# A change to a kernel

A Trainium2 kernel in raw Bass. Each change is traced through the code before it is run; then its result is given, and at the end why.

## The inputs

From the reference program:

~~~python
kernel_name = 'mk_gnn_resnorm_d1_gnn_r32_0fced4'
_drawn_inputs = setup_inputs
def setup_inputs(seed: int=0):
    np.random.seed(seed)
    _w = jnp.asarray
    def _rec_inputs():
        import jax
        import jax.numpy as jnp
        _gk = jax.random.key(seed)
        x = -6.415e-05 + 1 * jax.random.normal(jax.random.fold_in(_gk, 1), (625, 512), jnp.float32)
        _s = jax.random.randint(jax.random.fold_in(_gk, 2), (10000,), 0, 625, jnp.int32)
        _d = jax.random.randint(jax.random.fold_in(_gk, 3), (10000,), 0, 625, jnp.int32)
        _loop = jnp.arange(625, dtype=jnp.int32)
        src = jnp.concatenate([_s, _d, _loop])
        dst = jnp.concatenate([_d, _s, _loop])
        _o = jnp.argsort(dst, stable=True)
        src = src[_o]
        dst = dst[_o]
        edge_type_8 = jax.random.randint(jax.random.fold_in(_gk, 12), (20625,), 0, 8, jnp.int32)
        return (x, src, dst, edge_type_8)
    x, src, dst, edge_type_8 = _rec_inputs()
    def _L0_gnn_setup():
        import jax, jax.numpy as jnp
        import numpy as np
        N = 625
        E = 5000
        D = 512
        R = 8
        key = jax.random.key(seed)
        ks = jax.random.split(key, 8)
        inp = {'input': jax.random.normal(ks[0], (N, D), dtype=jnp.float32), 'heads': jax.random.randint(ks[1], (E,), 0, N), 'tails': jax.random.randint(ks[2], (E,), 0, N), 'rel': jax.random.randint(ks[3], (E,), 0, R), 'W_self': jax.random.normal(ks[4], (D, D), dtype=jnp.float32) * 0.03, 'b_self': jnp.zeros((D,), dtype=jnp.float32), 'W_rel': jax.random.normal(ks[5], (2 * R, D, D), dtype=jnp.float32) * 0.03, 'b_rel': jnp.zeros((2 * R, D), dtype=jnp.float32)}
        return inp
    _L0_gnn_all = _L0_gnn_setup()
    _L0_gnn_in = {k: v for k, v in _L0_gnn_all.items() if k in ('W_self', 'b_self', 'W_rel', 'b_rel')}
    del _L0_gnn_all
    return {'x': x, 'src': src, 'dst': dst, 'edge_type_8': edge_type_8, 'L0_gnn_W_self': _L0_gnn_in['W_self'], 'L0_gnn_b_self': _L0_gnn_in['b_self'], 'L0_gnn_W_rel': _L0_gnn_in['W_rel'], 'L0_gnn_b_rel': _L0_gnn_in['b_rel']}
def setup_inputs(seed=0):
    import zlib
    import numpy as np
    out = dict(_drawn_inputs(seed))
    spreads = {'L0_gnn_b_self': (0.0, 0.379), 'L0_gnn_b_rel': (0.0, 0.1)}
    factors = {}
    for name, (base, spread) in spreads.items():
        noise = np.random.default_rng([zlib.crc32(name.encode()), seed]).standard_normal(out[name].shape)
        drawn = base * np.exp(spread * noise) if base else spread * noise
        out[name] = jnp.asarray(drawn.astype(out[name].dtype))
    for name, factor in factors.items():
        out[name] = (out[name] * factor).astype(out[name].dtype)
    return out
~~~

## The kernel

This version passes the check below. Parts that the changes do not touch are left out, as marked.

~~~python
import concourse.bass as bass
from concourse import mybir
from contextlib import ExitStack
N = 625
D = 512
R = 8
E = 20625
P = 128
NB = (N + P - 1) // P
NP = NB * P
KD = D // P
LASTP = N - (NB - 1) * P
# ... lines 13 to 22 stand in the diff
CAP = CAP_T * P
BUCKETS = R * NB * TS
COLS = BUCKETS * HALVES
# ... lines 26 to 35 stand in the diff
W_SCALE = 32.0
H_SCALE = X_SCALE * W_SCALE
EPS = 1e-5
# ... lines 39 to 42 left out
def build(nc, x, xt, src, dst, et, w_self, b_self, w, b, out):
    f32, f16, i32 = mybir.dt.float32, mybir.dt.float16, mybir.dt.int32
# ... lines 45 to 47 left out
    ds = bass.ds
    key_row = nc.dram_tensor("key_row", (CHUNKS, EP, CH_T), f16, kind="Internal").ap()
    ctx = ExitStack()
    with ctx:
        def sb(name, shape, dt):
            return ctx.enter_context(nc.sbuf_tensor(name, shape, dt))
        def sem(name):
            return ctx.enter_context(nc.semaphore(name))
        Hb = sb("Hb", [P, SLOTS, NB, 2, D], f16)
# ... lines 57 to 75 stand in the diff
        whl = sb("whl", [P, 2, 2, KD * D], f16)
# ... lines 77 to 84 stand in the diff
        ei = sb("ei", [EP, ET], i32)
# ... lines 86 to 97 stand in the diff
        thresholds = sb("thresholds", [1, MAX_ROUNDS], f32)
        ident = sb("ident", [P, P], f16)
        ident_f = sb("ident_f", [P, P], f32)
        ones = sb("ones", [P, 2], f16)
        zeros = sb("zeros", [P, P], f16)
        zero_f = sb("zero_f", [P, 1], f32)
        offset = sb("offset", [P, 1], f32)
        carry = sb("carry", [P, 1], f32)
# ... lines 106 to 110 left out
        stats = sb("stats", [P, NB, 6], f32)
        mv = sb("mv", [P, NB, 2], f32)
# ... lines 113 to 125 stand in the diff
        out_done = sem("out_done")
        const_done = sem("const_done")
        const_step = sem("const_step")
        x_hi = sem("x_hi")
        x_lo = sem("x_lo")
        w_hi = sem("w_hi")
        w_lo = sem("w_lo")
        small = sem("small")
        key_done = sem("key_done")
        h_mm = sem("h_mm")
        h_t = sem("h_t")
# ... lines 137 to 139 left out
        scan_done = sem("scan_done")
        carry_done = sem("carry_done")
        m_done = sem("m_done")
        rank_mm = sem("rank_mm")
        total_done = sem("total_done")
        total_mm = sem("total_mm")
        round_step = sem("round_step")
        rounds_done = sem("rounds_done")
# ... lines 148 to 153 stand in the diff
        a_mm = sem("a_mm")
        a_ev = sem("a_ev")
        t_mm = sem("t_mm")
# ... lines 157 to 165 stand in the diff
        def gate(e):
            e.sem_inc(gates, 1)
# ... lines 168 to 170 left out
            return reg
        def p2_pairs(k, par):
# ... lines 173 to 197 stand in the diff
                        sp.wait_ge(rank_mm, rnd * CHUNKS + it * CH_BUF + c + 1)
                        sp.dma_start(kbuf[:, c, :],
# ... lines 200 to 206 stand in the diff
                load_w(rnd * SINGLES + SINGLES - 1, SINGLES - 1, 1)
                load_w(rnd * SINGLES + SINGLES, 0, 0)
                sp.wait_ge(h_mm, rnd * GPR + GPR + NB)
                sp.dma_start(xn[:, 0:NB - 1, :],
                             x[0:(NB - 1) * P, :].rearrange("(m p) d -> p m d", p=P)).then_inc(xn_in, 16)
                sp.dma_start(xn[0:LASTP, NB - 1, :], x[(NB - 1) * P:N, :]).then_inc(xn_in, 16)
                for m in range(NB):
                    sp.wait_ge(o_done, rnd * NB + m + 1)
                    rows = P if m < NB - 1 else LASTP
                    sp.dma_start(out[m * P:m * P + rows, :], o[0:rows, m, :]).then_inc(out_done, 16)
                sp.wait_ge(rounds_done, rnd + 1)
                gate(sp)
                sp.reg_load(reg, rounds_i[0:1, 0:1])
                sp.sem_inc(rounds_read, 1)
                sp.wait_ge(out_done, rnd * (16 * NB) + 16 * NB + 1)
                gate(sp)
# ... lines 223 to 228 stand in the diff
                 allow_small_or_imprecise_dtypes=True).then_inc(const_done, 1)
            iota(iota1[:, :], [[1, 256]], base=1, channel_multiplier=0,
                 allow_small_or_imprecise_dtypes=True).then_inc(const_done, 1)
            iota(bucket_id[:, :], [[1, 1]], base=0, channel_multiplier=1,
                 allow_small_or_imprecise_dtypes=True).then_inc(const_done, 1)
            iota(thresholds[:, :], [[CAP, MAX_ROUNDS]], base=0, channel_multiplier=0,
# ... lines 235 to 245 stand in the diff
            reg = rounds_loop(pool)
            def low(n, slot, gg, m):
                pool.wait_ge(h_hi, n + 1)
                nc.gpsimd.tensor_tensor(Hb[:, ds(slot, 1), m, 1, :].rearrange("p a d -> p (a d)"),
                                        t[:, gg % 2, :],
# ... lines 251 to 259 stand in the diff
                pool.wait_ge(rounds_done, rnd + 1)
                gate(pool)
                pool.reg_load(reg, rounds_i[0:1, 0:1])
                pool.sem_inc(rounds_read, 1)
# ... lines 264 to 293 stand in the diff
                    nc.scalar.activation(A[par][:, hb, 0:2 * TW], b_a[:, 0:2 * TW], ACT.Copy)\
                        .then_inc(a_ev, 1)
                if kind == "A2":
                    act.wait_ge(a_mm, U * 2 + 5)
# ... lines 298 to 308 stand in the diff
                        high(rnd * GPR + G * 2 * NB + gg, G * 2 + gg // NB, gg, gg % NB)
                        w_turn(rnd, G, gg)
# ... lines 311 to 313 left out
                def relation(i, k, par, with_h):
                    for what, j in P2:
# ... lines 316 to 318 left out
                        elif with_h:
                            gg = par * NB + j
                            high(rnd * GPR + k * (2 * NB) + SLOTS * NB + gg, k * 2 + par, gg, j)
                            w_turn(rnd, k + SLOTS // 2, gg)
                with act.Fori(0, 3) as k:
# ... lines 324 to 345 stand in the diff
                act.sem_inc(rounds_read, 1)
        @block.vector
        def _(dve):
            v = nc.vector
            dve.sem_inc(t_ev, 1)
            dve.sem_inc(acc_ev, 1)
            dve.sem_inc(rounds_read, 1)
            steps = [0]
            def step(ins):
# ... lines 355 to 407 stand in the diff
            def transposes_out(U, hb, par):
                dve.wait_ge(t_mm, U + 1)
                v.tensor_copy(AT[par][:, :, hb * P:(hb + 1) * P], b_t).then_inc(t_ev, 1)
# ... lines 411 to 446 stand in the diff
                dve.wait_ge(round_step, rnd * 4 + 2)
                v.tensor_scalar(over[:, :], thresholds[:, :], most[0:1, 0:1], None, ALU.is_lt)\
                    .then_inc(round_step, 1)
                dve.wait_ge(round_step, rnd * 4 + 3)
                v.tensor_reduce(rounds_f[:, :], over[:, :], AX.X, ALU.add).then_inc(round_step, 1)
                dve.wait_ge(round_step, rnd * 4 + 4)
# ... lines 453 to 490 stand in the diff
                        if kind == "T":
                            transposes_out(U + hb, hb, 0)
                        if kind == "A2" and hb + 2 < NB:
                            one_hots(U + hb + 2, hb + 2, hb % 2)
                def relation(i, k, par, with_h):
# ... lines 496 to 499 left out
                    for what, j in P2:
                        if what == "a":
                            kind, hb = A_STEPS[j]
                            if kind == "T":
                                transposes_out(rnd * UPR + u + hb, hb, 1 - par)
                            if kind == "A2" and hb + 2 < NB:
# ... lines 506 to 512 stand in the diff
                    relation(k * 2 + 1, k, 1, True)
                relation(R - 2, 3, 0, False)
                def messages(m):
                    dve.wait_ge(out_mm, rnd * NB + m + 1)
                    v.tensor_tensor(acc[:, m, :], acc[:, m, :], bank[m][:, :], ALU.add).then_inc(acc_ev, 1)
                def fin(m, n):
# ... lines 519 to 537 stand in the diff
                    v.tensor_scalar(o[0:rows, m, :], y[0:rows, m, :], mv[0:rows, m, 0:1],
                                    rstd[0:rows, m:m + 1], ALU.subtract, ALU.mult).then_inc(o_done, 1)
# ... lines 540 to 550 left out
        def _(pe):
            pe.sem_inc(rank_mm, CH_BUF)
            pe.sem_inc(route_mm, RING_B)
            pe.sem_inc(a_mm, 3)
            def h_products(dest, m, wslot, part=None):
                mm = []
                for k in range(KD):
                    for xh, wh in ((0, 0), (0, 1), (1, 0)):
                        mm.append((k, xh, wh))
                todo = mm if part is None else mm[part * 6:part * 6 + 6]
                for k, xh, wh in todo:
                    last = nc.tensor.matmul(dest[:, :], XT[:, k, xh, m * P:(m + 1) * P],
                                            whl[:, wslot, wh, k * D:(k + 1) * D],
# ... lines 564 to 576 stand in the diff
                    pe.wait_ge(h_t, n + 1)
                h_products(bank[gg % NB], gg % NB, gg // NB, part)
            def unit_step(U, kind, hb, par, up):
                if kind == "A01":
                    pe.wait_ge(a_oh, U + 1)
                    pe.wait_ge(a_ev, U * 2 + 1)
                    for j in range(2 * HALVES):
                        ts = j // HALVES
                        last = nc.tensor.matmul(b_a[:, ts * TW:(ts + 1) * TW], ohh[:, up, j, :], oht[:, up, j, :],
                                                start=j % HALVES == 0, stop=j % HALVES == HALVES - 1)
                    last.then_inc(a_mm, 1)
                if kind == "A2":
# ... lines 589 to 592 left out
                    last.then_inc(a_mm, 1)
                if kind == "T":
                    pe.wait_ge(a_ev, U * 2 + 3)
                    pe.wait_ge(t_ev, U + 1)
                    for tb in range(NB):
                        last = nc.tensor.transpose(b_t[:, tb, :], A[par][:, hb, tb * P:(tb + 1) * P], ident[:, :])
                    last.then_inc(t_mm, 1)
            with pe.Fori(0, reg) as rnd:
# ... lines 601 to 638 stand in the diff
                pe.wait_ge(h_t, rnd * GPR + SLOTS * NB + NB)
                for m in range(NB):
                    nc.tensor.matmul(bank[m][:, :], zeros[:, :], whl[:, 0, 0, 0:D], start=True, stop=False,
                                     skip_group_check=True)
                def relation(i, k, slot, par, build_next, with_h):
                    up = (1 + par) % 2
                    pe.wait_ge(t_ev, rnd * UPR + (i + 1) * NB + 1)
                    pe.wait_ge(h_lo, rnd * GPR + (i * 2 + 1) * NB + 2)
# ... lines 647 to 690 left out
    xt = np.zeros((KD, P, NP), x.dtype)
# ... lines 692 to 695 left out
        "src": tiles(inputs["src"]),
        "dst": tiles(inputs["dst"]),
        "et": tiles(inputs["edge_type_8"]),
# ... lines 699 to 711 left out
~~~

## The check

Each version is built for the chip and then run in the instruction-level simulator with its race detector on. The run must end, and the outputs must be finite and agree with the reference within bounds. A version can fail by a data race, a semaphore race, a deadlock, NaN or inf, wrong values, a read of memory that it has not written, or a refusal by the build. The simulator fills memory that was never written with NaN and refuses most reads of bytes that still belong to an earlier tile.

## Change 1, to the kernel above

~~~diff
--- before.py
+++ after.py
@@ -13,10 +13,12 @@
 EP = 125
 ET = E // EP
 CH_T = 11
-CHUNKS = ET // CH_T
+CHUNKS = 16
 CH_E = CH_T * EP
 CH_S = CH_E + CH_E % 2
-CH_BUF = 5
+CH_BUF = 8
+CH_GROUPS = [1, 1, 2, 1, 1, 1, 1, 2]
+NO_BUCKET = 200.0
 TS = 3
 TW = 210
 HALVES = CAP_T = 2
@@ -26,10 +28,15 @@
 MAX_ROUNDS = (E + CAP - 1) // CAP
 SINGLES = 2 * R
 SLOTS = 10
-G1 = 3
-RB = 5
-BATCHES = ET // RB
-RING_B = 3
+G1 = 2
+G2 = 4
+RB = 3
+BPP = 28
+BATCHES = (G2 - G1) * BPP
+ET_R = BATCHES * RB
+RING_B = 7
+B_GROUPS = [3, 3, 3, 3, 2] * 2
+assert sum(CH_GROUPS) == 2 * NB and sum(B_GROUPS) == BPP and G1 * CH_BUF == CHUNKS
 GPR = SINGLES * NB
 UPR = R * NB
 X_SCALE = 2.0
@@ -57,19 +64,19 @@
         def slot_f32(s, parts=P):
             return Hb[0:parts, s, :, :, :].rearrange("p m h d -> p (m h d)").bitcast(f32)
         x_stage = slot_f32(6).rearrange("p (k n) -> p k n", k=KD)
-        bself = slot_f32(7)[:, 0:D]
+        bself = slot_f32(5)[:, 0:D]
         xn = slot_f32(6).rearrange("p (m d) -> p m d", m=NB)
-        relu_o = slot_f32(7).rearrange("p (m d) -> p m d", m=NB)
+        xs = slot_f32(7).rearrange("p (m d) -> p m d", m=NB)
         y = slot_f32(8).rearrange("p (m d) -> p m d", m=NB)
         o = slot_f32(9).rearrange("p (m d) -> p m d", m=NB)
-        rank_raw = Hb[0:BUCKETS, 8:10, :, :, :].rearrange("p s m h d -> p (s m h d)")
+        rank_raw = Hb[0:BUCKETS, 7:10, :, :, :].rearrange("p s m h d -> p (s m h d)")
         kbuf = rank_raw[:, 0:CH_BUF * CH_S].rearrange("p (c e) -> p c e", c=CH_BUF)[:, :, 0:CH_E]
-        scan = rank_raw[:, CH_BUF * CH_S:CH_BUF * CH_S + 2 * CH_E].bitcast(f32)
         AB = sb("AB", [P, 2, 2, NB * NP], f16)
         A = [AB[:, p, 0, :].rearrange("p (m n) -> p m n", m=NB) for p in range(2)]
         AT = [AB[:, p, 1, :].rearrange("p (m n) -> p m n", m=NB) for p in range(2)]
         AB_flat = AB[:, :, :, :].rearrange("p a b n -> p (a b n)")
-        RT_W = P + 2 * COLS
+        scan = AB_flat[0:BUCKETS, 0:4 * CH_S].bitcast(f32).rearrange("p (c e) -> p c e", c=2)[:, :, 0:CH_E]
+        RT_W = 2 * P + COLS
         route = AB_flat[0:EP, 0:RING_B * RB * RT_W].rearrange("p (b t w) -> p b t w", b=RING_B, t=RB)
         XT = sb("XT", [P, KD, 2, NP], f16)
         wf = sb("wf", [P, 2, KD * D], f32)
@@ -77,8 +84,10 @@
         bias = sb("bias", [P, 2, D], f32)
         t = sb("t", [P, 2, D], f32)
         acc = sb("acc", [P, NB, D], f32)
-        ohh = sb("ohh", [P, 2, TS * HALVES, P], f16)
-        oht = sb("oht", [P, 2, TS * HALVES, TW], f16)
+        oh = sb("oh", [P, 2 * TS * HALVES * (P + TW)], f16)
+        ohh = oh[:, 0:2 * TS * HALVES * P].rearrange("p (u t w) -> p u t w", u=2, t=TS * HALVES)
+        oht = oh[:, 2 * TS * HALVES * P:].rearrange("p (u t w) -> p u t w", u=2, t=TS * HALVES)
+        place = oh[0:EP, 0:RING_B * RB * P].rearrange("p (b t w) -> p b t w", b=RING_B, t=RB)
         edges = sb("edges", [P, 2, COLS], f32)
         si = sb("si", [EP, ET], i32)
         di = sb("di", [EP, ET], i32)
@@ -86,12 +95,12 @@
         hb_f = sb("hb_f", [EP, ET], f32)
         ts_f = sb("ts_f", [EP, ET], f32)
         tmp_f = sb("tmp_f", [EP, ET], f32)
-        head1 = sb("head1", [EP, ET], f32)
-        tail1 = sb("tail1", [EP, ET], f32)
+        head1 = sb("head1", [EP, ET_R], f32)
+        tail1 = sb("tail1", [EP, ET_R], f32)
         key = sb("key", [EP, CHUNKS, CH_T], f16)
-        half = sb("half", [EP, ET], f32)
-        lo1 = sb("lo1", [EP, ET], f32)
-        col = sb("col", [EP, ET], f32)
+        half = sb("half", [EP, ET_R], f32)
+        lo1 = sb("lo1", [EP, ET_R], f32)
+        col = sb("col", [EP, ET_R], f32)
         iota0 = sb("iota0", [P, 256], f16)
         iota1 = sb("iota1", [P, 256], f16)
         bucket_id = sb("bucket_id", [P, 1], f32)
@@ -113,13 +122,14 @@
         sd = sb("sd", [P, NB], f32)
         rstd = sb("rstd", [P, NB], f32)
         bank = [ctx.enter_context(nc.psum_tensor(f"bank{i}", [P, 512], f32)) for i in range(8)]
-        b_total, b_rank, b_sorted = bank[5], bank[6], bank[7]
+        b_total, b_rank, b_heads, b_tails = bank[5], bank[6], bank[7], bank[5]
         b_h2, b_a = bank[5], bank[6]
         b_t = bank[7][:, 0:NP // 2].bitcast(f16).rearrange("p (m n) -> p m n", m=NB)
         edges_in = sem("edges_in")
-        x_in = sem("x_in")
-        self_in = sem("self_in")
+        x_in = [sem(f"x_in{k}") for k in range(KD)]
+        bself_in = sem("bself_in")
         w_in = [sem("w_in0"), sem("w_in1")]
+        b_in = [sem("b_in0"), sem("b_in1")]
         key_out = sem("key_out")
         key_in = [sem(f"key_in{c}") for c in range(CH_BUF)]
         xn_in = sem("xn_in")
@@ -148,6 +158,8 @@
         rounds_read = sem("rounds_read")
         place_step = sem("place_step")
         route_oh = sem("route_oh")
+        route_h = sem("route_h")
+        route_t = sem("route_t")
         route_mm = sem("route_mm")
         sorted_done = sem("sorted_done")
         a_oh = sem("a_oh")
@@ -157,9 +169,11 @@
         t_ev = sem("t_ev")
         out_mm = sem("out_mm")
         acc_ev = sem("acc_ev")
-        relu_done = sem("relu_done")
+        xs_done = sem("xs_done")
+        pads = sem("pads")
         fin_step = sem("fin_step")
         sd_done = sem("sd_done")
+        sd_first = sem("sd_first")
         o_done = sem("o_done")
         gates = sem("gates")
         block = ctx.enter_context(nc.Block())
@@ -173,25 +187,20 @@
             return 2 * k + par, (4 * k + 2 * par) % SLOTS
         @block.sync
         def _(sp):
-            sp.dma_start(si[:, :], src).then_inc(edges_in, 16)
-            sp.dma_start(di[:, :], dst).then_inc(edges_in, 16)
-            sp.dma_start(ei[:, :], et).then_inc(edges_in, 16)
-            sp.dma_start(x_stage, xt).then_inc(x_in, 16)
-            sp.dma_start(wf[:, 1, :], w_self).then_inc(self_in, 16)
+            for k in range(KD):
+                sp.dma_start(x_stage[:, k, :], xt[:, k, :]).then_inc(x_in[k], 16)
+                sp.dma_start(wf[:, 1, k * D:(k + 1) * D], w_self[:, k * D:(k + 1) * D]).then_inc(x_in[k], 16)
             sp.dma_start(wf[:, 0, :], w[0, :, :]).then_inc(w_in[0], 16)
-            sp.dma_start(bself, b_self.to_broadcast([P, D])).then_inc(self_in, 16)
-            sp.dma_start(bias[:, 0, :], b[0:1, :].to_broadcast([P, D])).then_inc(w_in[0], 16)
+            sp.dma_start(bself, b_self.to_broadcast([P, D])).then_inc(bself_in, 16)
             reg = rounds_loop(sp)
             def load_w(S, s, slot):
                 sp.wait_ge(w_lo, S)
                 sp.dma_start(wf[:, slot, :], w[ds(s, 1), :, :].rearrange("a p n -> (a p) n"))\
                     .then_inc(w_in[slot], 16)
-                sp.wait_ge(h_t, NB * S)
-                sp.dma_start(bias[:, slot, :], b[ds(s, 1), :].to_broadcast([P, D]))\
-                    .then_inc(w_in[slot], 16)
             with sp.Fori(0, reg) as rnd:
                 with sp.Fori(0, G1) as it:
                     load_w(rnd * SINGLES + it * 2 + 1, it * 2 + 1, 1)
+                    load_w(rnd * SINGLES + it * 2 + 2, it * 2 + 2, 0)
                     sp.wait_ge(key_out, 16)
                     sp.wait_ge(out_done, rnd * (16 * NB) + 1)
                     for c in range(CH_BUF):
@@ -200,7 +209,6 @@
                                      key_row[ds(it * CH_BUF + c, 1), :, :]
                                      .rearrange("c p t -> c (p t)").to_broadcast([BUCKETS, CH_E]))\
                             .then_inc(key_in[c], 16)
-                    load_w(rnd * SINGLES + it * 2 + 2, it * 2 + 2, 0)
                 with sp.Fori(G1, R - 1) as it:
                     load_w(rnd * SINGLES + it * 2 + 1, it * 2 + 1, 1)
                     load_w(rnd * SINGLES + it * 2 + 2, it * 2 + 2, 0)
@@ -223,6 +231,11 @@
         @block.gpsimd
         def _(pool):
             pool.sem_inc(h_lo, 2)
+            pool.sem_inc(m_done, 2)
+            pool.memset(zero_f[:, :], 0.0).then_inc(const_step, 1)
+            pool.memset(key[:, CHUNKS - 1, :], NO_BUCKET).then_inc(pads, 1)
+            for a in (head1, tail1):
+                pool.memset(a[:, ET:ET_R], 0.0).then_inc(pads, 1)
             pool.sem_inc(out_done, 1)
             iota = nc.gpsimd.iota
             iota(iota0[:, :], [[1, 256]], base=0, channel_multiplier=0,
@@ -235,11 +248,10 @@
                  allow_small_or_imprecise_dtypes=True).then_inc(const_done, 1)
             pool.memset(ones[:, :], 1.0).then_inc(const_done, 1)
             pool.memset(zeros[:, :], 0.0).then_inc(const_done, 1)
-            pool.memset(zero_f[:, :], 0.0).then_inc(const_done, 1)
             pool.memset(offset[:, :], 0.0).then_inc(const_done, 1)
             pool.memset(ident[:, :], 0.0).then_inc(const_step, 1)
             pool.memset(ident_f[:, :], 0.0).then_inc(const_step, 1)
-            pool.wait_ge(const_step, 2)
+            pool.wait_ge(const_step, 3)
             for m in (ident, ident_f):
                 pool.affine_select(out=m[:, :], in_=m[:, :], compare_op=ALU.not_equal, fill=1.0, base=0,
                                    pattern=[[-1, P]], channel_multiplier=1).then_inc(const_done, 1)
@@ -251,9 +263,29 @@
                                         Hb[:, ds(slot, 1), m, 0, :].rearrange("p a d -> p (a d)"),
                                         ALU.subtract).then_inc(h_lo, 1)
             with pool.Fori(0, reg) as rnd:
-                with pool.Fori(0, SLOTS // 2) as g:
+                with pool.Fori(0, G1) as it:
+                    gg = 0
+                    for c in range(CH_BUF):
+                        pool.wait_ge(scan_done, rnd * CHUNKS + it * CH_BUF + c + 1)
+                        nc.gpsimd.tensor_tensor(kbuf[:, c, :], scan[:, c % 2, :], kbuf[:, c, :], ALU.mult)\
+                            .then_inc(m_done, 1)
+                        for _ in range(CH_GROUPS[c]):
+                            low(rnd * GPR + it * (2 * NB) + gg, it * 2 + gg // NB, gg, gg % NB)
+                            gg += 1
+                with pool.Fori(G1, G2) as it:
+                    B = 0
                     for gg in range(2 * NB):
-                        low(rnd * GPR + g * (2 * NB) + gg, g * 2 + gg // NB, gg, gg % NB)
+                        for _ in range(B_GROUPS[gg]):
+                            pool.wait_ge(route_oh, rnd * BATCHES + it * BPP + (B + 1 - G1 * BPP))
+                            j = it * (BPP * RB) + (B * RB - G1 * BPP * RB)
+                            nc.gpsimd.tensor_tensor(
+                                route[:, B % RING_B, :, P:2 * P], place[:, B % RING_B, :, :],
+                                tail1[:, ds(j, RB)].unsqueeze(2).to_broadcast([EP, RB, P]), ALU.mult)\
+                                .then_inc(route_t, 1)
+                            B += 1
+                        low(rnd * GPR + it * (2 * NB) + gg, it * 2 + gg // NB, gg, gg % NB)
+                for gg in range(2 * NB):
+                    low(rnd * GPR + G2 * 2 * NB + gg, G2 * 2 + gg // NB, gg, gg % NB)
                 with pool.Fori(0, R - SLOTS // 2) as g:
                     for gg in range(2 * NB):
                         low(rnd * GPR + g * (2 * NB) + SLOTS * NB + gg, g * 2 + gg // NB, gg, gg % NB)
@@ -264,30 +296,40 @@
         @block.scalar
         def _(act):
             act.sem_inc(a_ev, 1)
+            act.dma_start(si[:, :], src).then_inc(edges_in, 16)
+            act.dma_start(di[:, :], dst).then_inc(edges_in, 16)
+            act.dma_start(ei[:, :], et).then_inc(edges_in, 16)
+            act.dma_start(bias[:, 0, :], b[0:1, :].to_broadcast([P, D])).then_inc(b_in[0], 16)
+            act.wait_ge(const_step, 1)
+            nc.scalar.activation(sd[:, 0:1], zero_f[:, :], ACT.Sqrt).then_inc(sd_first, 1)
             def split_w(source, slot):
                 nc.scalar.activation(whl[:, slot, 0, :], source, ACT.Copy, scale=W_SCALE).then_inc(w_hi, 1)
-            act.wait_ge(x_in, 16)
-            nc.scalar.activation(XT[:, :, 0, :], x_stage, ACT.Copy, scale=X_SCALE).then_inc(x_hi, 1)
-            act.wait_ge(self_in, 32)
-            split_w(wf[:, 1, :], 1)
-            act.wait_ge(w_in[0], 32)
+            for k in range(KD):
+                act.wait_ge(x_in[k], 32)
+                nc.scalar.activation(XT[:, k, 0, :], x_stage[:, k, :], ACT.Copy, scale=X_SCALE)\
+                    .then_inc(x_hi, 1)
+                nc.scalar.activation(whl[:, 1, 0, k * D:(k + 1) * D], wf[:, 1, k * D:(k + 1) * D], ACT.Copy,
+                                     scale=W_SCALE).then_inc(x_hi, 1)
+            act.wait_ge(w_in[0], 16)
             split_w(wf[:, 0, :], 0)
             act.wait_ge(key_done, 1)
             act.dma_start(key_row.rearrange("c p t -> p c t"), key[:, :, :]).then_inc(key_out, 16)
             reg = rounds_loop(act)
-            def next_w(S, m, slot):
-                act.wait_ge(w_in[slot], m * 32 + 32)
+            def next_w(S, s, m, slot):
+                act.wait_ge(w_in[slot], m * 16 + 16)
                 act.wait_ge(h_mm, NB * S)
                 split_w(wf[:, slot, :], slot)
+                act.wait_ge(h_t, NB * S)
+                act.dma_start(bias[:, slot, :], b[ds(s, 1), :].to_broadcast([P, D])).then_inc(b_in[slot], 16)
             def high(n, slot, gg, m):
                 act.wait_ge(h_t, n + NB + 1)
                 nc.scalar.activation(Hb[:, ds(slot, 1), m, 0, :].rearrange("p a d -> p (a d)"),
                                      t[:, gg % 2, :], ACT.Copy).then_inc(h_hi, 1)
             def w_turn(rnd, G, gg):
                 if gg == 1:
-                    next_w(rnd * SINGLES + G * 2 + 1, rnd * R + G, 1)
+                    next_w(rnd * SINGLES + G * 2 + 1, G * 2 + 1, rnd * R + G, 1)
                 if gg == NB + 1:
-                    next_w(rnd * SINGLES + G * 2 + 2, rnd * R + G + 1, 0)
+                    next_w(rnd * SINGLES + G * 2 + 2, (G * 2 + 2) % SINGLES, rnd * R + G + 1, 0)
             def unit_step(U, kind, hb, par):
                 if kind == "A01":
                     act.wait_ge(a_mm, U * 2 + 4)
@@ -298,11 +340,25 @@
                     nc.scalar.activation(A[par][:, hb, 2 * TW:3 * TW], b_a[:, 0:TW], ACT.Copy)\
                         .then_inc(a_ev, 1)
             with act.Fori(0, reg) as rnd:
-                with act.Fori(0, G1 + 1) as G:
+                with act.Fori(0, G1) as G:
                     for gg in range(2 * NB):
                         high(rnd * GPR + G * (2 * NB) + gg, G * 2 + gg // NB, gg, gg % NB)
                         w_turn(rnd, G, gg)
-                G = G1 + 1
+                with act.Fori(G1, G2) as G:
+                    B = 0
+                    for gg in range(2 * NB):
+                        for _ in range(B_GROUPS[gg]):
+                            act.wait_ge(route_oh, rnd * BATCHES + G * BPP + (B + 1 - G1 * BPP))
+                            for i in range(RB):
+                                j = G * (BPP * RB) + (B * RB + i - G1 * BPP * RB)
+                                last = nc.scalar.activation(
+                                    route[:, B % RING_B, i, 0:P], place[:, B % RING_B, i, :], ACT.Copy,
+                                    scale=head1[:, ds(j, 1)])
+                            last.then_inc(route_h, 1)
+                            B += 1
+                        high(rnd * GPR + G * (2 * NB) + gg, G * 2 + gg // NB, gg, gg % NB)
+                        w_turn(rnd, G, gg)
+                G = G2
                 for s in range(20):
                     if s % 2:
                         gg = s // 2
@@ -324,22 +380,16 @@
                     relation(k * 2, k, 0, True)
                     relation(k * 2 + 1, k, 1, True)
                 relation(R - 2, 3, 0, False)
-                def relu(m):
-                    act.wait_ge(acc_ev, rnd * NB + m + 2)
-                    if m == 0:
-                        act.wait_ge(xn_in, rnd * 32 + 32)
-                    nc.scalar.activation(relu_o[:, m, :], acc[:, m, :], ACT.Relu, scale=1.0 / H_SCALE)\
-                        .then_inc(relu_done, 1)
-                def deviation(m):
+                act.wait_ge(xn_in, rnd * 32 + 32)
+                for m in range(NB):
+                    rows = P if m < NB - 1 else LASTP
+                    nc.scalar.activation(xs[0:rows, m, :], xn[0:rows, m, :], ACT.Copy, scale=H_SCALE)\
+                        .then_inc(xs_done, 1)
+                for m in range(NB):
                     rows = P if m < NB - 1 else LASTP
                     act.wait_ge(fin_step, rnd * (5 * NB) + m * 5 + 4)
                     nc.scalar.activation(sd[0:rows, m:m + 1], mv[0:rows, m, 1:2], ACT.Sqrt)\
                         .then_inc(sd_done, 1)
-                for m in range(NB):
-                    relu(m)
-                    if m:
-                        deviation(m - 1)
-                deviation(NB - 1)
                 act.wait_ge(rounds_done, rnd + 1)
                 gate(act)
                 act.reg_load(reg, rounds_i[0:1, 0:1])
@@ -355,53 +405,66 @@
                 steps[0] += 1
                 ins.then_inc(small, 1)
                 dve.wait_ge(small, steps[0])
+            def x_part(k):
+                dve.wait_ge(x_hi, 2 * k + 2)
+                v.scalar_tensor_tensor(XT[:, k, 1, :], x_stage[:, k, :], X_SCALE, XT[:, k, 0, :],
+                                       ALU.mult, ALU.subtract)
+                v.scalar_tensor_tensor(whl[:, 1, 1, k * D:(k + 1) * D], wf[:, 1, k * D:(k + 1) * D], W_SCALE,
+                                       whl[:, 1, 0, k * D:(k + 1) * D], ALU.mult, ALU.subtract)\
+                    .then_inc(x_lo, 1)
             dve.wait_ge(edges_in, 48)
+            dve.wait_ge(pads, 3)
             step(v.tensor_scalar(hb_f[:, :], si[:, :], float(P), None, ALU.is_ge))
             for i in range(2, NB):
                 step(v.scalar_tensor_tensor(hb_f[:, :], si[:, :], float(P * i), hb_f[:, :], ALU.is_ge, ALU.add))
             step(v.tensor_scalar(ts_f[:, :], di[:, :], float(TW), None, ALU.is_ge))
             step(v.scalar_tensor_tensor(ts_f[:, :], di[:, :], float(2 * TW), ts_f[:, :], ALU.is_ge, ALU.add))
             step(v.scalar_tensor_tensor(tmp_f[:, :], ei[:, :], float(NB * TS), ts_f[:, :], ALU.mult, ALU.add))
-            v.scalar_tensor_tensor(key[:, :, :].rearrange("p c t -> p (c t)"), hb_f[:, :], float(TS),
+            v.scalar_tensor_tensor(key[:, :, :].rearrange("p c t -> p (c t)")[:, 0:ET], hb_f[:, :], float(TS),
                                    tmp_f[:, :], ALU.mult, ALU.add).then_inc(key_done, 1)
-            step(v.tensor_scalar(head1[:, :], si[:, :], 1.0, None, ALU.add))
-            step(v.scalar_tensor_tensor(head1[:, :], hb_f[:, :], -float(P), head1[:, :], ALU.mult, ALU.add))
-            step(v.tensor_scalar(tail1[:, :], di[:, :], 1.0, None, ALU.add))
-            step(v.scalar_tensor_tensor(tail1[:, :], ts_f[:, :], -float(TW), tail1[:, :], ALU.mult, ALU.add))
+            for k in range(KD):
+                x_part(k)
+            step(v.tensor_scalar(head1[:, 0:ET], si[:, :], 1.0, None, ALU.add))
+            step(v.scalar_tensor_tensor(head1[:, 0:ET], hb_f[:, :], -float(P), head1[:, 0:ET], ALU.mult, ALU.add))
+            step(v.tensor_scalar(tail1[:, 0:ET], di[:, :], 1.0, None, ALU.add))
+            step(v.scalar_tensor_tensor(tail1[:, 0:ET], ts_f[:, :], -float(TW), tail1[:, 0:ET], ALU.mult, ALU.add))
             def split_w(n, source, slot):
                 dve.wait_ge(w_hi, n)
                 v.scalar_tensor_tensor(whl[:, slot, 1, :], source, W_SCALE, whl[:, slot, 0, :],
                                        ALU.mult, ALU.subtract).then_inc(w_lo, 1)
-            dve.wait_ge(x_hi, 1)
-            for k in range(KD):
-                v.scalar_tensor_tensor(XT[:, k, 1, :], x_stage[:, k, :], X_SCALE, XT[:, k, 0, :],
-                                       ALU.mult, ALU.subtract).then_inc(x_lo, 1)
-            split_w(1, wf[:, 1, :], 1)
-            split_w(2, wf[:, 0, :], 0)
-            dve.wait_ge(self_in, 32)
+            dve.wait_ge(x_lo, KD)
+            dve.sem_inc(w_lo, 1)
+            split_w(1, wf[:, 0, :], 0)
+            dve.wait_ge(bself_in, 16)
             for m in range(NB):
                 dve.wait_ge(h_mm, m + 1)
                 v.scalar_tensor_tensor(acc[:, m, :], bself, H_SCALE, bank[m][:, :], ALU.mult, ALU.add)\
                     .then_inc(h_t, 1)
-            dve.wait_ge(const_done, 10)
+            dve.wait_ge(const_done, 9)
             dve.wait_ge(key_done, 1)
             reg = rounds_loop(dve)
-            def evacuate(n, gg, source):
+            def evacuate(rnd, G, gg, source, shift=0):
+                n = rnd * GPR + G * (2 * NB) + (gg + shift)
+                if gg % NB == 0:
+                    m = rnd * R + G + shift // (2 * NB)
+                    dve.wait_ge(b_in[gg // NB], m * 16 + 16)
                 dve.wait_ge(h_mm, n + NB + 1)
                 dve.wait_ge(h_lo, n + 1)
                 v.scalar_tensor_tensor(t[:, gg % 2, :], bias[:, gg // NB % 2, :], H_SCALE, source[:, :],
                                        ALU.mult, ALU.add).then_inc(h_t, 1)
             def w_turn(rnd, G, gg):
                 if gg == 1:
-                    split_w(rnd * SINGLES + G * 2 + 3, wf[:, 1, :], 1)
+                    split_w(rnd * SINGLES + G * 2 + 2, wf[:, 1, :], 1)
                 if gg == NB + 1:
-                    split_w(rnd * SINGLES + G * 2 + 4, wf[:, 0, :], 0)
+                    split_w(rnd * SINGLES + G * 2 + 3, wf[:, 0, :], 0)
             def one_hots(U, u_local, par):
                 dve.wait_ge(a_mm, U * 2 + 1)
-                for j in range(TS * HALVES):
-                    c = u_local * (TS * HALVES) + j
-                    v.tensor_scalar(ohh[:, par, j, :], iota1[:, 0:P], edges[:, 0, ds(c, 1)], None,
-                                    ALU.is_equal)
+                T = TS * HALVES
+                v.tensor_tensor(ohh[:, par, :, :], iota1[:, 0:P].unsqueeze(1).to_broadcast([P, T, P]),
+                                edges[:, 0, ds(u_local * T, T)].unsqueeze(2).to_broadcast([P, T, P]),
+                                ALU.is_equal)
+                for j in range(T):
+                    c = u_local * T + j
                     last = v.tensor_scalar(oht[:, par, j, :], iota1[:, 0:TW], edges[:, 1, ds(c, 1)], None,
                                            ALU.is_equal)
                 last.then_inc(a_oh, 1)
@@ -411,36 +474,37 @@
             with dve.Fori(0, reg) as rnd:
                 v.tensor_copy(carry[0:BUCKETS, :], offset[0:BUCKETS, :]).then_inc(carry_done, 1)
                 with dve.Fori(0, G1) as it:
+                    gg = 0
                     for c in range(CH_BUF):
                         C = rnd * CHUNKS + it * CH_BUF + c
-                        dve.wait_ge(carry_done, rnd * (CHUNKS + 1) + it * CH_BUF + c + 1)
                         dve.wait_ge(key_in[c], rnd * (16 * G1) + it * 16 + 16)
                         v.tensor_scalar(kbuf[:, c, :], kbuf[:, c, :], bucket_id[0:BUCKETS, :], None,
                                         ALU.is_equal).then_inc(mask_done, 1)
                         dve.wait_ge(mask_done, C + 1)
-                        v.tensor_tensor_scan(scan, kbuf[:, c, :],
+                        dve.wait_ge(m_done, C + 1)
+                        dve.wait_ge(carry_done, rnd * (CHUNKS + 1) + it * CH_BUF + c + 1)
+                        v.tensor_tensor_scan(scan[:, c % 2, :], kbuf[:, c, :],
                                              zero_f[0:BUCKETS, :].to_broadcast([BUCKETS, CH_E]),
                                              carry[0:BUCKETS, :], ALU.add, ALU.add).then_inc(scan_done, 1)
                         dve.wait_ge(scan_done, C + 1)
-                        v.tensor_copy(carry[0:BUCKETS, :], scan[:, CH_E - 1:CH_E]).then_inc(carry_done, 1)
-                        v.scalar_tensor_tensor(kbuf[:, c, :], scan, 0.0, kbuf[:, c, :], ALU.max, ALU.mult)\
-                            .then_inc(m_done, 1)
-                        for gg in (2 * c, 2 * c + 1):
-                            evacuate(rnd * GPR + it * (2 * NB) + gg, gg, bank[gg % NB])
+                        v.tensor_copy(carry[0:BUCKETS, :], scan[:, c % 2, CH_E - 1:CH_E])\
+                            .then_inc(carry_done, 1)
+                        for _ in range(CH_GROUPS[c]):
+                            evacuate(rnd, it, gg, bank[gg % NB])
                             w_turn(rnd, it, gg)
-                        dve.wait_ge(m_done, C + 1)
+                            gg += 1
                 dve.wait_ge(carry_done, rnd * (CHUNKS + 1) + CHUNKS + 1)
                 v.tensor_tensor(total[0:BUCKETS, :], carry[0:BUCKETS, :], offset[0:BUCKETS, :], ALU.subtract)\
                     .then_inc(total_done, 1)
                 dve.wait_ge(total_done, rnd + 1)
                 v.tensor_scalar(offset[:, :], offset[:, :], -float(CAP), None, ALU.add).then_inc(round_step, 1)
                 dve.wait_ge(rank_mm, rnd * CHUNKS + CHUNKS + CH_BUF)
-                v.tensor_scalar(half[:, :], b_rank[0:EP, 0:ET], float(P + 1), None, ALU.is_ge)\
+                v.tensor_scalar(half[:, :], b_rank[0:EP, 0:ET_R], float(P + 1), None, ALU.is_ge)\
                     .then_inc(place_step, 1)
                 dve.wait_ge(place_step, rnd * 3 + 1)
-                v.scalar_tensor_tensor(lo1[:, :], half[:, :], -float(P), b_rank[0:EP, 0:ET], ALU.mult, ALU.add)\
+                v.scalar_tensor_tensor(lo1[:, :], half[:, :], -float(P), b_rank[0:EP, 0:ET_R], ALU.mult, ALU.add)\
                     .then_inc(place_step, 1)
-                v.scalar_tensor_tensor(col[:, :], key[:, :, :].rearrange("p c t -> p (c t)"), float(HALVES),
+                v.scalar_tensor_tensor(col[:, :], key[:, :, :].rearrange("p c t -> p (c t)")[:, 0:ET_R], float(HALVES),
                                        half[:, :], ALU.mult, ALU.add).then_inc(place_step, 1)
                 dve.wait_ge(total_mm, rnd + 1)
                 v.tensor_reduce(most[:, :], b_total[0:1, 0:BUCKETS], AX.X, ALU.max).then_inc(round_step, 1)
@@ -453,38 +517,39 @@
                 dve.wait_ge(rounds_read, rnd * 4 + 1)
                 v.tensor_copy(rounds_i[:, :], rounds_f[:, :]).then_inc(rounds_done, 1)
                 dve.wait_ge(place_step, rnd * 3 + 3)
-                def batch(B):
-                    dve.wait_ge(route_mm, rnd * BATCHES + B + 1)
-                    for i in range(RB):
-                        j = B * RB + i
-                        oh = route[:, B % RING_B, i, :]
-                        v.tensor_scalar(oh[:, 0:P], iota1[0:EP, 0:P], lo1[:, j:j + 1], None, ALU.is_equal)
-                        v.tensor_scalar(oh[:, P:P + COLS], iota0[0:EP, 0:COLS], col[:, j:j + 1],
-                                        head1[:, j:j + 1], ALU.is_equal, ALU.mult)
-                        last = v.tensor_scalar(oh[:, P + COLS:RT_W], iota0[0:EP, 0:COLS], col[:, j:j + 1],
-                                               tail1[:, j:j + 1], ALU.is_equal, ALU.mult)
-                    last.then_inc(route_oh, 1)
-                for gg in range(2 * NB):
-                    for B in range(3 * gg, 3 * gg + 3):
-                        batch(B)
-                    evacuate(rnd * GPR + G1 * 2 * NB + gg, gg, bank[gg % NB])
-                    w_turn(rnd, G1, gg)
-                for B in range(6 * NB, BATCHES):
-                    batch(B)
+                gate(dve)
+                with dve.Fori(G1, G2) as it:
+                    B = 0
+                    for gg in range(2 * NB):
+                        for _ in range(B_GROUPS[gg]):
+                            dve.wait_ge(route_mm, rnd * BATCHES + it * BPP + (B + 1 - G1 * BPP))
+                            j = it * (BPP * RB) + (B * RB - G1 * BPP * RB)
+                            v.tensor_tensor(place[:, B % RING_B, :, :],
+                                            iota1[0:EP, 0:P].unsqueeze(1).to_broadcast([EP, RB, P]),
+                                            lo1[:, ds(j, RB)].unsqueeze(2).to_broadcast([EP, RB, P]),
+                                            ALU.is_equal)
+                            for i in range(RB):
+                                last = v.tensor_scalar(route[:, B % RING_B, i, 2 * P:RT_W],
+                                                       iota0[0:EP, 0:COLS], col[:, ds(j + i, 1)], None,
+                                                       ALU.is_equal)
+                            last.then_inc(route_oh, 1)
+                            B += 1
+                        evacuate(rnd, it, gg, bank[gg % NB])
+                        w_turn(rnd, it, gg)
                 dve.wait_ge(route_mm, rnd * BATCHES + BATCHES + RING_B)
                 for p in range(2):
                     v.memset(A[p][:, :, TS * TW:NP], 0.0)
-                v.tensor_copy(edges[:, :, :].rearrange("p a c -> p (a c)"), b_sorted[:, 0:2 * COLS])\
-                    .then_inc(sorted_done, 1)
-                dve.wait_ge(sorted_done, rnd + 1)
-                G = G1 + 1
+                v.tensor_copy(edges[:, 0, :], b_heads[:, 0:COLS]).then_inc(sorted_done, 1)
+                v.tensor_copy(edges[:, 1, :], b_tails[:, 0:COLS]).then_inc(sorted_done, 1)
+                dve.wait_ge(sorted_done, rnd * 2 + 2)
+                G = G2
                 U = rnd * UPR
                 one_hots(U, 0, 0)
                 one_hots(U + 1, 1, 1)
                 for s in range(20):
                     if s % 2:
                         gg = s // 2
-                        evacuate(rnd * GPR + G * 2 * NB + gg, gg, bank[gg % NB])
+                        evacuate(rnd, 0, gg, bank[gg % NB], G * 2 * NB)
                         w_turn(rnd, G, gg)
                     if P1C[s] is not None:
                         kind, hb = A_STEPS[P1C[s]]
@@ -506,7 +571,7 @@
                                 one_hots(rnd * UPR + u + hb + 2, u + hb + 2, (up + hb) % 2)
                         elif with_h:
                             gg = par * NB + j
-                            evacuate(rnd * GPR + k * (2 * NB) + SLOTS * NB + gg, gg, b_h2)
+                            evacuate(rnd, k, gg, b_h2, SLOTS * NB)
                             w_turn(rnd, k + SLOTS // 2, gg)
                 with dve.Fori(0, 3) as k:
                     relation(k * 2, k, 0, True)
@@ -519,19 +584,21 @@
                     dve.wait_ge(fin_step, rnd * (5 * NB) + m * 5 + n)
                 def statistics(m):
                     rows = P if m < NB - 1 else LASTP
-                    dve.wait_ge(relu_done, rnd * NB + m + 1)
-                    v.tensor_tensor(y[0:rows, m, :], relu_o[0:rows, m, :], xn[0:rows, m, :], ALU.add)\
-                        .then_inc(fin_step, 1)
+                    dve.wait_ge(xs_done, rnd * NB + m + 1)
+                    dve.wait_ge(acc_ev, rnd * NB + m + 2)
+                    v.scalar_tensor_tensor(y[0:rows, m, :], acc[0:rows, m, :], 0.0, xs[0:rows, m, :],
+                                           ALU.max, ALU.add).then_inc(fin_step, 1)
                     fin(m, 1)
                     v.bn_stats(stats[0:rows, m, :], y[0:rows, m, :]).then_inc(fin_step, 1)
                     fin(m, 2)
                     gate(dve)
                     v.bn_aggr(mv[0:rows, m, :], stats[0:rows, m, :]).then_inc(fin_step, 1)
                     fin(m, 3)
-                    v.tensor_scalar(mv[0:rows, m, 1:2], mv[0:rows, m, 1:2], EPS, None, ALU.add)\
+                    v.tensor_scalar(mv[0:rows, m, 1:2], mv[0:rows, m, 1:2], EPS * H_SCALE ** 2, None, ALU.add)\
                         .then_inc(fin_step, 1)
                 def normalise(m):
                     rows = P if m < NB - 1 else LASTP
+                    dve.wait_ge(sd_first, 1)
                     dve.wait_ge(sd_done, rnd * NB + m + 1)
                     v.reciprocal(rstd[0:rows, m:m + 1], sd[0:rows, m:m + 1]).then_inc(fin_step, 1)
                     fin(m, 5)
@@ -564,13 +631,18 @@
                                             start=(k, xh, wh) == mm[0], stop=(k, xh, wh) == mm[-1])
                 if part != 0:
                     last.then_inc(h_mm, 1)
-            pe.wait_ge(x_lo, KD)
-            pe.wait_ge(w_lo, 1)
-            for m in range(NB):
-                h_products(bank[m], m, 1)
-            pe.wait_ge(const_done, 10)
+            for k in range(KD):
+                pe.wait_ge(x_lo, k + 1)
+                for m in range(NB):
+                    for xh, wh in ((0, 0), (0, 1), (1, 0)):
+                        last = nc.tensor.matmul(bank[m][:, :], XT[:, k, xh, m * P:(m + 1) * P],
+                                                whl[:, 1, wh, k * D:(k + 1) * D],
+                                                start=(k, xh, wh) == (0, 0, 0), stop=(k, xh, wh) == (KD - 1, 1, 0))
+                    if k == KD - 1:
+                        last.then_inc(h_mm, 1)
+            pe.wait_ge(const_done, 9)
             reg = rounds_loop(pe)
-            def group(rnd, n, S, gg, part=None):
+            def group(n, S, gg, part=None):
                 if part != 1:
                     if gg % NB == 0:
                         pe.wait_ge(w_lo, S + 2)
@@ -601,38 +673,45 @@
                 pe.wait_ge(acc_ev, rnd * NB + 1)
                 gate(pe)
                 with pe.Fori(0, G1) as it:
-                    for gg in range(2 * NB):
-                        group(rnd, rnd * GPR + it * (2 * NB) + gg, rnd * SINGLES + it * 2 + gg // NB, gg)
-                        if gg % 2:
-                            c = gg // 2
-                            pe.wait_ge(m_done, rnd * CHUNKS + it * CH_BUF + c + 1)
-                            tiles = kbuf[:, c, :].rearrange("b (p t) -> b t p", t=CH_T)
-                            for i in range(CH_T):
-                                last = nc.tensor.matmul(b_rank[0:EP, ds(it * (CH_BUF * CH_T) + c * CH_T + i, 1)],
-                                                        tiles[:, i, :], ones[0:BUCKETS, 0:1],
-                                                        start=True, stop=True)
-                            last.then_inc(rank_mm, 1)
+                    gg = 0
+                    for c in range(CH_BUF):
+                        for _ in range(CH_GROUPS[c]):
+                            group(rnd * GPR + it * (2 * NB) + gg, rnd * SINGLES + it * 2 + gg // NB, gg)
+                            gg += 1
+                        pe.wait_ge(m_done, rnd * CHUNKS + it * CH_BUF + c + 3)
+                        tiles = kbuf[:, c, :].rearrange("b (p t) -> b t p", t=CH_T)
+                        for i in range(CH_T):
+                            last = nc.tensor.matmul(b_rank[0:EP, ds(it * (CH_BUF * CH_T) + c * CH_T + i, 1)],
+                                                    tiles[:, i, :], ones[0:BUCKETS, 0:1],
+                                                    start=True, stop=True)
+                        last.then_inc(rank_mm, 1)
                 pe.wait_ge(total_done, rnd + 1)
                 nc.tensor.matmul(b_total[0:1, 0:BUCKETS], total[0:BUCKETS, :], ident_f[0:BUCKETS, 0:BUCKETS],
                                  start=True, stop=True).then_inc(total_mm, 1)
-                def batch(B):
-                    pe.wait_ge(route_oh, rnd * BATCHES + B + 1)
-                    for i in range(RB):
-                        j = B * RB + i
-                        oh = route[:, B % RING_B, i, :]
-                        last = nc.tensor.matmul(b_sorted[:, 0:2 * COLS], oh[:, 0:P], oh[:, P:RT_W],
-                                                start=j == 0, stop=j == ET - 1)
-                    last.then_inc(route_mm, 1)
-                for gg in range(2 * NB):
-                    group(rnd, rnd * GPR + G1 * 2 * NB + gg, rnd * SINGLES + G1 * 2 + gg // NB, gg)
-                    for B in range(3 * gg, 3 * gg + 3):
-                        batch(B)
-                for B in range(6 * NB, BATCHES):
-                    batch(B)
-                G = G1 + 1
+                pe.wait_ge(round_step, rnd * 4 + 2)
+                for dest in (b_heads, b_tails):
+                    nc.tensor.matmul(dest[:, 0:COLS], zeros[:, :], whl[:, 0, 0, 0:COLS], start=True, stop=False,
+                                     skip_group_check=True)
+                with pe.Fori(G1, G2) as it:
+                    B = 0
+                    for gg in range(2 * NB):
+                        group(rnd * GPR + it * (2 * NB) + gg, rnd * SINGLES + it * 2 + gg // NB, gg)
+                        for _ in range(B_GROUPS[gg]):
+                            n = rnd * BATCHES + it * BPP + (B + 1 - G1 * BPP)
+                            pe.wait_ge(route_h, n)
+                            pe.wait_ge(route_t, n)
+                            for i in range(RB):
+                                o_h = route[:, B % RING_B, i, :]
+                                nc.tensor.matmul(b_heads[:, 0:COLS], o_h[:, 0:P], o_h[:, 2 * P:RT_W],
+                                                 start=False, stop=False, skip_group_check=True)
+                                last = nc.tensor.matmul(b_tails[:, 0:COLS], o_h[:, P:2 * P], o_h[:, 2 * P:RT_W],
+                                                        start=False, stop=False, skip_group_check=True)
+                            last.then_inc(route_mm, 1)
+                            B += 1
+                G = G2
                 for s in range(20):
                     gg = s // 2
-                    group(rnd, rnd * GPR + G * 2 * NB + gg, rnd * SINGLES + G * 2 + gg // NB, gg, s % 2)
+                    group(rnd * GPR + G * 2 * NB + gg, rnd * SINGLES + G * 2 + gg // NB, gg, s % 2)
                     if P1C[s] is not None:
                         kind, hb = A_STEPS[P1C[s]]
                         unit_step(rnd * UPR + hb, kind, hb, 0, hb % 2)
~~~

### Trace

1. The hunks in order.
 - Constants: CHUNKS 16, CH_BUF 8, G1 2, G2 4, RB 3, BATCHES 56, ET_R 168, RING_B 7.
 - Views: `bself` moves to slot 5, `xs` takes slot 7, `kbuf` takes slots 7 to 9, and `scan` (doubled) goes into `AB`. `RT_W` becomes 496, and `oh` holds `ohh`, `oht` and `place`.
 - Edge arrays widen to 168 and `key` to 176. Banks 7 and 5 become `b_heads` and `b_tails`.
 - Semaphores: `x_in[k]`, `bself_in`, `b_in`, `route_h`, `route_t`, `xs_done`, `pads`, `sd_first`.
 - Sync: input loads split by k; bias and edge loads leave; both weight loads precede the keys.
 - GpSimd: pads, the rank multiply, the tail multiply.
 - Scalar: edge and bias DMAs, early Sqrt, per-k splits, head scaling, `xs`.
 - Vector: `x_part`, `b_in` waits, scan ring, `place`, broadcast one-hots, scaled epsilon.
 - Tensor: per-k self product, two zeroing matmuls, two accumulating matmuls per tile.

2. Shapes. ET=165, CH_E=1375, CH_S=1376, BUCKETS=120, COLS=240. `CH_GROUPS` sums to 10, `B_GROUPS` to 28, and 2*8=16, so the assert holds. `kbuf` needs 11008 of 15360 elements. `scan` needs 5504 of 12800, `route` 21*496=10416 of 12800, and `place` 2688 of 4056. SBUF growth is about 80 bytes per partition.

3. Are the pad edges defined and harmless? `key[:, CHUNKS - 1, :]` is columns 165 to 175, set to 200, and the key formula writes 0:165. Vector waits `pads` 3 before `key_done`, so the key DMA sees both. 200 matches no bucket below 120, so chunk 15 gets rank 0. `lo1` is then 0 against `iota1` from 1, and `col` is 400 against 0..239. `head1` and `tail1` pads are zero. Nothing is read unwritten.

4. The multiply loses `max 0`. In a second round, carry starts at -256 and old edges get ranks at or below 0. `half` is 0 and `lo1` at most 0, so nothing matches. Ranks above 256 give `lo1` above 128, which also misses. Counts average about 172, exact in f16. The values stand.

5. Setup order. `x_hi` rises by 2 per k and `x_part(k)` waits 2k+2; PE waits `x_lo` k+1. `dve.sem_inc(w_lo, 1)` follows the wait on `x_lo` KD, so `load_w` S=1 cannot overwrite `wf[:, 1, :]` early. `split_w(1, ...)` for slot 0 makes `w_lo` 2, as PE's S+2 expects. Later `w_hi` targets drop by one: first turn 2, then 3, and the last in a round 17, matching 1 plus 16.

6. Does dropping `zero_f` from `const_done` leave the scan's read unordered? There are seven remaining increments plus two selects, 9. The selects come after `pool.wait_ge(const_step, 3)`, which counts `zero_f`. Closed. ACT's wait for 1 is met by the first of three memsets on one queue.

7. Bias. Slot 0 starts at 16 and Vector asks m*16+16: G=0 slot 0 wants 16, G=0 slot 1 wants 16 from the gg==1 turn, G=1 slot 0 wants 32. At shift 40, m is rnd*8+4; at shift 50, k+5. The overwrite waits `h_t` NB*S, that is 5 for self plus singles 0..S-2, exactly the old readers. The last turn uses (7*2+2)%16=0; `p2_pairs` already uses a modulus.

8. Scan ring. `m_done` starts at 2, and chunk C waits C+1, so the multiply of C-2 is complete before its slot is rewritten. PE waits c+3, so multiply c is done. Could these waits cycle? Multiply C needs only `scan_done` C+1. Before it GpSimd does the lows of chunk C-1, whose evacuations Vector finished before scan C. Evacuation n needs low n-2; in chunk 2 evacuation 2 needs low 0. PE's groups for chunk c precede its `m_done` wait. Closed.

9. Sync. For it=0 S=1,2 are met by setup, then all eight key loads issue. For it=1 S=3,4 need Vector's turns at gg 1 and 6 of it=0, whose keys are out. `rank_mm` starts at 8 and c=0 wants 9, PE's first chunk. Slot 7 meets `xs` of the round before: `out_done` orders it.

10. Routing ring. At it=2, B=0 the wait is 1, against an initial 7; B=7 wants 8, so batch 0 is done. 28 is a multiple of 7, so slots continue across trips. The last j is 84+81=165, covering 165..167. PE waits both `route_h` and `route_t`, so `route_mm` also covers ACT's and GpSimd's reads of `place`. `scan` bytes under `route`: Vector waited `rank_mm` for chunk 15, which implies the last multiply. ACT and GpSimd follow `route_oh`. The final `route_mm` of 63 guards `ohh`, `oht` and the `A` memsets. For a cycle: Vector at gg needs batches to 3gg-5, within group gg-2, whose high and low need evacuations already made.

11. PSUM. `b_total` and `b_tails` share bank 5. The second `round_step` of a round is the reduction of `b_total`, and PE waits rnd*4+2 before zeroing. The zeroing matmul reads `whl[:, 0, 0, 0:COLS]`: is ACT rewriting it? The slot-0 rewrite for single 4 was awaited by Vector (`w_hi` 5) before `total_done`; the next waits `h_mm` 30, after this matmul. `start=True` sets bits on columns 0:240, and `start=False` then adds, as the Trainium skill's PSUM page states for TRN2. Groups use banks 0 to 4, so no later start in the routing loop clears these bits.

12. Heads and tails. place times `head1` against one-hot `col` is the old product; values reach 128 and 210, exact in f16. The operands of GpSimd lie in SBUF, as the skill requires. The broadcast compares start at partition 0.

13. Slots 5 and 6 under `bself` and `x_stage` are rewritten at G=2 and G=3, after setup reads. `b_rank` columns 165..167 are written by chunk 15. The `A` region's previous-round readers precede `out_mm`, which Vector waited for.

14. Tail. y is H_SCALE times relu plus x; epsilon is scaled by H_SCALE squared, so the normalised output is unchanged. `xs` waits `xn_in`, itself after the last `h_mm`, beyond relation 3's reads of slot 7. `acc_ev` m+2 is raised by Vector's own message step. `sd_first` orders the early Sqrt before Vector's read of `sd`. The `fin_step` count stays 5.

15. No fault was found. The riskiest new access is the three-engine write of `route` over `scan` bytes, closed by `dve.wait_ge(rank_mm, rnd * CHUNKS + CHUNKS + CH_BUF)` and `route_oh`. The residual risk is a builder rule on the new broadcasts or the never-stopped accumulation. The forecast is a pass.

Verdict before the run: it passes the check (chance of passing: 83 in 100).

### Result

The version failed with a semaphore race.

~~~text
SemaphoreRace: The program ends on core 0 but no engine of the core is ordered after these semaphore increments. Wait for each on core 0 before the program ends (a plain Pool drain also waits for Pool's own DMAs):
  semaphore $108 b_in0: Activation (I-2628) (incremented it to 144)
~~~

## Trying a fix

The message says that the increment which takes `b_in0` to 144 is one that no engine waits for before the program ends. ACT gives `b_in[0]` 16 in setup and 16 in each `next_w` call for slot 0. A round has eight such calls, G=0 to 7, so one round ends at 16+8*16=144. The last call loads row 16%16=0 for a next round. Vector's `evacuate` asks m*16+16 with m at most 7, thus 128. Formerly this bias load incremented `w_in[slot]`; that semaphore's last value is still awaited by `next_w`. The new `b_in` and its DMA line set the fault off. `b_in[1]` ends at 128, which Vector awaits. The repair must await 144 per round; ACT, the issuer, can do so at its round end.

~~~diff
--- before.py
+++ after.py
@@ -391,4 +391,5 @@
                     nc.scalar.activation(sd[0:rows, m:m + 1], mv[0:rows, m, 1:2], ACT.Sqrt)\
                         .then_inc(sd_done, 1)
+                act.wait_ge(b_in[0], rnd * (16 * R) + 16 * R + 16)
                 act.wait_ge(rounds_done, rnd + 1)
                 gate(act)
~~~

The new wait asks 144 in round 0 and 128 more in each later round, which is the exact total issued by then. The DMA was issued earlier in ACT's own order and needs nothing further from ACT, so no cycle arises. The next round's increments come after the wait. No space is added. The message lists no other semaphore, so the remaining risk is wrong values that the end check may have hidden. Chance of passing: 90 in 100.

The patched version passed the check.

The run confirms that the wait for 144 ends the semaphore race and that the outputs then agree; the patched version was not run on a chip. The wait cures the fault: the last bias load is ordered before ACT leaves the round. It gives up only that load's freedom to run on past the round's end. Vector, which already waits on `b_in`, could wait there after its last relation instead.

## Why change 1 failed

The rule comes from the message: some engine must be ordered after every DMA's increment before the program ends. In the kernel before the change `next_w` kept it, since its wait for `m * 32 + 32` reaches 288 at m=8, the bias copies included. No output of this run reads the last bias. What a late increment would do to a later run on a chip is not settled.

The trace in hindsight. Step 7 went wrong. It matched each wait against the bias it needs (16, 16, 32) and noted that "The last turn uses (7*2+2)%16=0", but closed on the index being legal. It never asked who waits for that last copy when the loop ends after one round.

Two printed formulas show the gap. For slot 0 `w_turn` passes `rnd * R + G + 1` to `next_w` as the `m` of its wait on `w_in`, while `evacuate` computes the `m` of its wait on `b_in` as `rnd * R + G + shift // (2 * NB)`, which is one lower in the same turn.

Step 15 then put the residual risk on the broadcasts and the never-stopped accumulation; the patched version passed with both unchanged. The recounted numbers of steps 5, 8 and 11 hold. Those of step 10 hold too, except that `3gg-5` is exact only through gg=3. `B_GROUPS` gives two batches at gg=4, so from there the last batch needed is lower (6 at gg=4, 9 at gg=5). It still lies within group gg-2, so the step's conclusion stands.

To carry over. When a DMA's increment moves to another semaphore, compare that semaphore's final total in the last round with the highest value any engine waits for before the program ends.
